# A change to a kernel

A Trainium2 kernel in raw Bass. Each change is traced through the code before it is run; then its result is given, and at the end why.

## The inputs

From the reference program:

~~~python
kernel_name = 'mk_adj_preln_d1_adj_r2_39692c'
_drawn_inputs = setup_inputs
def setup_inputs(seed: int=0):
    np.random.seed(seed)
    _w = jnp.asarray
    def _rec_inputs():
        import jax
        import jax.numpy as jnp
        _gk = jax.random.key(seed)
        x = -0.001547 + 1.001 * jax.random.normal(jax.random.fold_in(_gk, 1), (64, 128, 128), jnp.float32)
        _w = (1.0 + jnp.arange(128, dtype=jnp.float32)) ** (-0.5)
        _w = _w / _w.mean()
        _pij = jnp.clip(0.125 * _w[:, None] * _w[None, :], 0.0, 1.0)
        _a = jax.random.uniform(jax.random.fold_in(_gk, 2), (64, 128, 128)) < _pij
        _a = jnp.logical_or(_a, jnp.swapaxes(_a, -1, -2))
        _a = jnp.logical_or(_a, jnp.eye(128, dtype=bool))
        _af = _a.astype(jnp.float32)
        _af = _af * jax.random.uniform(jax.random.fold_in(_gk, 3), (64, 128, 128), jnp.float32, 0.05, 4.99997)
        adj = _af
        return (x, adj)
    x, adj = _rec_inputs()
    def _L0_gnn_setup():
        import jax, jax.numpy as jnp
        import numpy as np
        B, N, NAB, NF, NG = (8, 128, 128, 128, 64)
        CUTOFF = 5.0
        LN2 = float(np.log(2.0))
        def ssp(x):
            return jax.nn.softplus(x) - LN2
        key = jax.random.key(seed)
        ks = jax.random.split(key, 12)
        r = jax.random.normal(ks[0], (B, N, NAB), dtype=jnp.float32)
        e = jax.random.uniform(ks[1], (B, N, N), dtype=jnp.float32) * CUTOFF
        A = (jax.random.uniform(ks[2], (B, N, N)) < 0.3).astype(jnp.float32)
        s = 0.05
        W1 = jax.random.normal(ks[3], (NF, NG), dtype=jnp.float32) * s
        b1 = jnp.zeros((NF,), jnp.float32)
        W2 = jax.random.normal(ks[4], (NF, NF), dtype=jnp.float32) * s
        b2 = jnp.zeros((NF,), jnp.float32)
        Wa = jax.random.normal(ks[5], (NF, NAB), dtype=jnp.float32) * s
        Wd1 = jax.random.normal(ks[6], (NAB, NF), dtype=jnp.float32) * s
        bd1 = jnp.zeros((NAB,), jnp.float32)
        Wd2 = jax.random.normal(ks[7], (NAB, NAB), dtype=jnp.float32) * s
        bd2 = jnp.zeros((NAB,), jnp.float32)
        return {'r': r, 'e': e, 'A': A, 'W1': W1, 'b1': b1, 'W2': W2, 'b2': b2, 'Wa': Wa, 'Wd1': Wd1, 'bd1': bd1, 'Wd2': Wd2, 'bd2': bd2}
    _L0_gnn_all = _L0_gnn_setup()
    _L0_gnn_in = {k: v for k, v in _L0_gnn_all.items() if k in ('W1', 'b1', 'W2', 'b2', 'Wa', 'Wd1', 'bd1', 'Wd2', 'bd2')}
    del _L0_gnn_all
    return {'x': x, 'adj': adj, 'L0_gnn_W1': _L0_gnn_in['W1'], 'L0_gnn_b1': _L0_gnn_in['b1'], 'L0_gnn_W2': _L0_gnn_in['W2'], 'L0_gnn_b2': _L0_gnn_in['b2'], 'L0_gnn_Wa': _L0_gnn_in['Wa'], 'L0_gnn_Wd1': _L0_gnn_in['Wd1'], 'L0_gnn_bd1': _L0_gnn_in['bd1'], 'L0_gnn_Wd2': _L0_gnn_in['Wd2'], 'L0_gnn_bd2': _L0_gnn_in['bd2']}
def setup_inputs(seed=0):
    import zlib
    import numpy as np
    out = dict(_drawn_inputs(seed))
    spreads = {'L0_gnn_b1': (0.0, 0.1),
     'L0_gnn_b2': (0.0, 0.1),
     'L0_gnn_bd1': (0.0, 0.346),
     'L0_gnn_bd2': (0.0, 0.1)}
    factors = {}
    for name, (base, spread) in spreads.items():
        noise = np.random.default_rng([zlib.crc32(name.encode()), seed]).standard_normal(out[name].shape)
        drawn = base * np.exp(spread * noise) if base else spread * noise
        out[name] = jnp.asarray(drawn.astype(out[name].dtype))
    for name, factor in factors.items():
        out[name] = (out[name] * factor).astype(out[name].dtype)
    return out
~~~

## The kernel

This version passes the check below.

~~~python
import numpy as np
import concourse.bass as bass
from concourse import mybir
from contextlib import ExitStack
B, N, F, M = 64, 128, 128, 64
P = 128
ROWS_PER_TILE = 8
TILES = N // ROWS_PER_TILE
GROUPS = 4
ROWS = N // GROUPS
HALF = GROUPS * N
QUARTERS = 4
QT = TILES // QUARTERS
CUTOFF = 5.0
OFFSETS = np.arange(M, dtype=np.float32) * np.float32(CUTOFF / (M - 1))
WIDTH = OFFSETS[1] - OFFSETS[0]
COEFF = float(np.float32(-0.5) / (WIDTH * WIDTH))
LN2 = 0.6931471805599453
EXP_CEILING = 2.0 ** 60
SAFE_Z = 40.0
EPS = 1e-5
SLOT_Y, SLOT_HIDDEN, SLOT_X, SLOT_RF, SLOT_OUT = 2, 4, 10, 12, 14
SLOTS = [SLOT_Y, SLOT_HIDDEN, SLOT_X, SLOT_RF, SLOT_OUT]
STEP_STATS, STEP_NORM = 5, 7
STEP_EXP, STEP_CEILING, STEP_LN, STEP_SOFTPLUS = 5, 7, 9, 11
STEP_B2 = 3
FIRST_SLOTS = 2
def gnn_kernel(nc, x_t, adj_t, dist_rows, w1, w1_t, w2_t, wa_t, wd1_t, wd2_t, b1, b2, bd1, bd2,
               neg_offsets, selectors, identity, out_t):
    fp32 = mybir.dt.float32
    bf16 = mybir.dt.bfloat16
    fp32r = mybir.dt.float32r
    ALU = mybir.AluOpType
    ACT = mybir.ActivationFunctionType
    AX = mybir.AxisListType.X
    ctx = ExitStack()
    with ctx:
        def sb(name, shape, dt=fp32):
            return ctx.enter_context(nc.sbuf_tensor(name, shape, dt))
        def ps(name, shape):
            return ctx.enter_context(nc.psum_tensor(name, shape, fp32))
        def sem(name):
            return ctx.enter_context(nc.semaphore(name))
        w1_nat = sb("w1_nat", [P, M])
        w1_abs = sb("w1_abs", [P, M])
        w1_sb = sb("w1_sb", [P, F])
        w1_high = sb("w1_high", [P, F], fp32r)
        w1_low = sb("w1_low", [P, F], fp32r)
        w2_sb = sb("w2_sb", [P, F])
        wa_sb = sb("wa_sb", [P, F])
        wd1_sb = sb("wd1_sb", [P, F])
        wd2_sb = sb("wd2_sb", [P, F])
        b1_col = sb("b1_col", [P, 1])
        b1_shift = sb("b1_shift", [P, 1])
        bd1_col = sb("bd1_col", [P, 1])
        b2_all = sb("b2_all", [P, F])
        bd2_all = sb("bd2_all", [P, F])
        offs_col = sb("offs_col", [P, 1])
        half_col = sb("half_col", [P, 1])
        power_col = sb("power_col", [P, 1])
        sel_sb = sb("sel_sb", [3 * ROWS, TILES, P], bf16)
        ident = sb("ident", [P, P])
        z_bound = sb("z_bound", [P, 2])
        z_most = sb("z_most", [1, 1])
        z_safe = sb("z_safe", [1, 1], mybir.dt.int32)
        x_sb = sb("x_sb", [P, 2, F])
        adj_sb = sb("adj_sb", [P, 2, N])
        dist_in = sb("dist_in", [ROWS, 2, HALF])
        dist_rest = sb("dist_rest", [ROWS, HALF])
        dist_mid = sb("dist_mid", [ROWS, HALF], bf16)
        dist3 = sb("dist3", [3 * ROWS, 2, HALF], bf16)
        diag = sb("diag", [P, N, ROWS])
        stats = sb("stats", [P, 6])
        mean_var = sb("mean_var", [P, 2])
        var_eps = sb("var_eps", [P, 1])
        rstd = sb("rstd", [P, 1])
        xn = sb("xn", [P, F])
        xnt = sb("xnt", [P, N])
        rf = sb("rf", [P, 2, F])
        rf_b2 = sb("rf_b2", [P, F])
        x_bd2 = sb("x_bd2", [P, 4, F])
        y_sb = sb("y_sb", [P, F])
        yt = sb("yt", [P, N])
        zd = sb("zd", [P, N])
        soft_d = sb("soft_d", [P, N])
        hd = sb("hd", [P, N])
        out_sb = sb("out_sb", [P, F])
        sq = sb("sq", [P, 2, HALF])
        gauss = sb("gauss", [P, 2, HALF])
        parts = sb("parts", [P, 2, 2, HALF], fp32r)
        soft = sb("soft", [P, 2, 2 * HALF])
        h = sb("h", [P, 2, 2 * HALF])
        msg = sb("msg", [P, 4, 2, HALF])
        z_ps = ps("z_ps", [P, 2, 2 * HALF])
        dist_ps = ps("dist_ps", [P, HALF])
        filt_ps = ps("filt_ps", [P, 2, HALF])
        y_ps = ps("y_ps", [P, HALF])
        slot_ps = dist_ps[:, 0:P]
        first_ps = filt_ps[:, 0, 0:P]
        bound_ps = filt_ps[0:1, 1, 0:P]
        weights_in = sem("weights_in")
        batch_in = sem("batch_in")
        cleared = sem("cleared")
        own_step = sem("own_step")
        bound_ready = sem("bound_ready")
        bound_row = sem("bound_row")
        flag_set = sem("flag_set")
        diag_zeroed = sem("diag_zeroed")
        diag_set = sem("diag_set")
        dist_split = sem("dist_split")
        dist_ready = sem("dist_ready")
        sq_done = sem("sq_done")
        gauss_done = sem("gauss_done")
        high_done = sem("high_done")
        parts_done = sem("parts_done")
        z_ready = sem("z_ready")
        exp_done = sem("exp_done")
        clamp_done = sem("clamp_done")
        ln_done = sem("ln_done")
        h_done = sem("h_done")
        filt_ready = sem("filt_ready")
        msg_done = sem("msg_done")
        summed = sem("summed")
        y_done = sem("y_done")
        slot_ready = sem("slot_ready")
        slot_done = sem("slot_done")
        mean_done = sem("mean_done")
        var_ready = sem("var_ready")
        rstd_done = sem("rstd_done")
        xn_done = sem("xn_done")
        rf_b2_done = sem("rf_b2_done")
        soft_d_exp = sem("soft_d_exp")
        soft_d_cut = sem("soft_d_cut")
        soft_d_ln = sem("soft_d_ln")
        hd_done = sem("hd_done")
        out_written = sem("out_written")
        FILT_CREDIT, MSG_CREDIT, Y_CREDIT, OUT_CREDIT = 2, 8, 1, 32
        def slot_count(b, slot):
            return FIRST_SLOTS + len(SLOTS) * b + SLOTS.index(slot) + 1
        block = ctx.enter_context(nc.Block())
        LOADS = 16 * 3
        @block.sync
        def _(sp):
            def load(b, buf):
                sp.dma_start(dist_in[:, buf, :], dist_rows[:, b, :]).then_inc(batch_in, 16)
                sp.dma_start(x_sb[:, buf, :], x_t[:, b, :]).then_inc(batch_in, 16)
                sp.dma_start(adj_sb[:, buf, :], adj_t[:, b, :]).then_inc(batch_in, 16)
            def store(b, count):
                sp.wait_ge(slot_done, count)
                sp.dma_start(out_t[:, b, :], out_sb[:, :]).then_inc(out_written, 16)
            sp.sem_inc(out_written, OUT_CREDIT)
            load(0, 0)
            for dst, src in ((offs_col, neg_offsets), (w1_nat, w1), (w1_sb[0:M, :], w1_t), (w1_sb[M:2 * M, :], w1_t),
                             (b1_col, b1), (ident, identity), (sel_sb, selectors), (wa_sb, wa_t), (w2_sb, w2_t),
                             (b2_all, b2.partition_broadcast(P)), (bd2_all, bd2.partition_broadcast(P)),
                             (wd1_sb, wd1_t), (wd2_sb, wd2_t), (bd1_col, bd1)):
                sp.dma_start(dst[:], src).then_inc(weights_in, 16)
            sp.wait_ge(batch_in, LOADS)
            load(1, 1)
            sp.wait_ge(dist_split, 2)
            load(2, 0)
            with sp.Fori(1, B - 2) as b:
                sp.wait_ge(dist_split, b + 2)
                load(b + 2, b % 2)
                store(b - 1, slot_count(b, SLOT_OUT))
            for b in range(B - 2, B + 1):
                store(b - 1, slot_count(b, SLOT_OUT) if b < B else slot_count(B, SLOT_HIDDEN) + 1)
            sp.wait_ge(out_written, OUT_CREDIT + 16 * B)
        WEIGHTS = 16 * 14
        @block.gpsimd
        def _(pool):
            def split(b, buf):
                src = dist_in[:, buf, :]
                nc.gpsimd.tensor_copy(dist3[0:ROWS, buf, :], src)
                pool.drain()
                nc.gpsimd.tensor_tensor(dist_rest[:, :], src, dist3[0:ROWS, buf, :], ALU.subtract)
                pool.drain()
                nc.gpsimd.tensor_copy(dist_mid[:, :], dist_rest[:, :])
                pool.drain()
                nc.gpsimd.tensor_copy(dist3[ROWS:2 * ROWS, buf, :], dist_mid[:, :])
                nc.gpsimd.tensor_tensor(dist3[2 * ROWS:3 * ROWS, buf, :], dist_rest[:, :], dist_mid[:, :],
                                        ALU.subtract)
                pool.drain().then_inc(dist_split, 1)
            def set_diag(b, q):
                r = ROWS // QUARTERS
                blocks = diag[:, :, :].rearrange("p (c r) s -> p c (r s)", c=GROUPS)
                first = q * r * (ROWS + 1)
                to = blocks[:, :, first:first + (r - 1) * (ROWS + 1) + 1:ROWS + 1]
                a = adj_sb[:, b % 2, :].rearrange("p (c r) -> p c r", c=GROUPS)[:, :, q * r:(q + 1) * r]
                nc.gpsimd.tensor_tensor(to, a, a, ALU.mult).then_inc(diag_set, 1)
            def norm_help(b):
                nc.gpsimd.tensor_tensor(x_bd2[:, b % 4, :], x_sb[:, b % 2, :], bd2_all[:, :], ALU.add)
                pool.wait_ge(var_ready, b + 1)
                nc.gpsimd.tensor_tensor(rstd[:, :], var_eps[:, :], power_col[:, :], ALU.pow).then_inc(rstd_done, 1)
            def rf_by_b2(b, count):
                pool.wait_ge(slot_done, count)
                nc.gpsimd.tensor_tensor(rf_b2[:, :], rf[:, b % 2, :], b2_all[:, :], ALU.mult).then_inc(rf_b2_done, 1)
            pool.wait_ge(batch_in, LOADS)
            split(0, 0)
            nc.gpsimd.memset(diag[:, :, :], 0.0).then_inc(diag_zeroed, 1)
            pool.wait_ge(weights_in, WEIGHTS)
            pool.wait_ge(cleared, 4)
            norm_help(0)
            pool.wait_ge(diag_zeroed, 1)
            for q in range(QUARTERS):
                set_diag(0, q)
            rf_by_b2(0, FIRST_SLOTS)
            with pool.Fori(0, B) as b:
                with pool.If(b < B - 1):
                    pool.wait_ge(batch_in, LOADS * (b + 2))
                    split(b + 1, (b + 1) % 2)
                with pool.Else():
                    pool.sem_inc(dist_split, 1)
                for q in range(QUARTERS):
                    if q == 1:
                        norm_help(b + 1)
                    if q == 3:
                        rf_by_b2(b + 1, slot_count(b, SLOT_RF))
                    pool.wait_ge(summed, MSG_CREDIT + 2 * TILES * b + 2 * QT * (q + 1))
                    set_diag(b + 1, q)
        @block.vector
        def _(dve):
            dve.sem_inc(msg_done, FILT_CREDIT)
            dve.sem_inc(y_done, Y_CREDIT)
            nc.vector.memset(y_sb[:, :], 0.0).then_inc(cleared, 1)
            nc.vector.memset(x_bd2[:, 3, :], 0.0).then_inc(cleared, 1)
            nc.vector.memset(power_col[:, :], -0.5).then_inc(cleared, 1)
            nc.vector.memset(half_col[:, :], 0.5).then_inc(cleared, 1)
            def norm_stats(b):
                nc.vector.bn_stats(stats[:, :], x_sb[:, b % 2, :])
                dve.drain()
                nc.vector.bn_aggr(mean_var[:, :], stats[:, :]).then_inc(mean_done, 1)
                dve.wait_ge(mean_done, b + 1)
                nc.vector.tensor_scalar(var_eps[:, :], mean_var[:, 1:2], EPS, None, ALU.add).then_inc(var_ready, 1)
            def normalise(b):
                dve.wait_ge(rstd_done, b + 1)
                nc.vector.tensor_scalar(xn[:, :], x_sb[:, b % 2, :], mean_var[:, 0:1], rstd[:, 0:1],
                                        ALU.subtract, ALU.mult).then_inc(xn_done, 1)
            def take_x(src, count):
                dve.wait_ge(slot_ready, count)
                nc.vector.tensor_scalar(xnt[:, :], src, 0.0, None, ALU.max).then_inc(slot_done, 1)
            def take_rf(b, src, count):
                dve.wait_ge(slot_ready, count)
                nc.vector.tensor_copy(rf[:, b % 2, :], src).then_inc(slot_done, 1)
            def take_y(count):
                dve.wait_ge(slot_ready, count)
                nc.vector.tensor_copy(yt[:, :], slot_ps).then_inc(slot_done, 1)
            def take_hidden(count):
                dve.wait_ge(slot_ready, count)
                nc.vector.tensor_scalar(zd[:, :], slot_ps, bd1_col[:, 0:1], None, ALU.add).then_inc(slot_done, 1)
            def cut_hidden(turn):
                dve.wait_ge(soft_d_exp, turn)
                nc.vector.tensor_scalar(soft_d[:, :], soft_d[:, :], EXP_CEILING, None, ALU.min).then_inc(soft_d_cut, 1)
            def softplus_hidden(turn):
                dve.wait_ge(soft_d_ln, turn)
                nc.vector.scalar_tensor_tensor(out=hd[:, :], in0=zd[:, :], scalar=-LN2, in1=soft_d[:, :],
                                               op0=ALU.add, op1=ALU.max).then_inc(hd_done, 1)
            def take_out(b, count, written):
                dve.wait_ge(slot_ready, count)
                dve.wait_ge(out_written, written)
                nc.vector.tensor_tensor(out_sb[:, :], slot_ps, x_bd2[:, b % 4, :], ALU.add).then_inc(slot_done, 1)
            def slot(b, n):
                if n == SLOT_Y:
                    take_y(slot_count(b, n))
                if n == SLOT_HIDDEN:
                    take_hidden(slot_count(b, n))
                if n == SLOT_X:
                    take_x(slot_ps, slot_count(b, n))
                if n == SLOT_RF:
                    take_rf(b + 1, slot_ps, slot_count(b, n))
                if n == SLOT_OUT:
                    take_out(b + 3, slot_count(b, n), 16 * b + 16)
            def between(b, n):
                if n == STEP_STATS:
                    dve.wait_ge(dist_split, b + 2)
                    norm_stats(b + 1)
                if n == STEP_NORM:
                    normalise(b + 1)
                if n == STEP_CEILING:
                    cut_hidden(b + 1)
                if n == STEP_SOFTPLUS:
                    softplus_hidden(b + 1)
            def clamp(tile, buf):
                dve.wait_ge(exp_done, tile + 1)
                nc.vector.tensor_scalar(soft[:, buf, :], soft[:, buf, :], EXP_CEILING, None, ALU.min).then_inc(clamp_done, 1)
            def split_high(tile, buf):
                dve.wait_ge(gauss_done, tile + 1)
                for u in range(2):
                    own_half = slice(u * M, (u + 1) * M)
                    nc.vector.tensor_copy(parts[own_half, buf, u, :], gauss[own_half, buf, :]).then_inc(high_done, 1)
            def split_low(tile, buf):
                for u in range(2):
                    own_half, other = slice(u * M, (u + 1) * M), slice((1 - u) * M, (2 - u) * M)
                    dve.wait_ge(high_done, 2 * tile + u + 1)
                    last = nc.vector.tensor_tensor(parts[other, buf, u, :], gauss[own_half, buf, :],
                                                   parts[own_half, buf, u, :].bitcast(fp32), ALU.subtract)
                last.then_inc(parts_done, 1)
            def messages(t, b, n):
                buf = n % 4
                slot(b, n)
                for u in range(2):
                    if u == 1:
                        split_high(t + 3, (n + 1) % 2)
                    dve.wait_ge(filt_ready, 2 * t + u + 1)
                    dve.wait_ge(summed, 2 * t + u + 1)
                    nc.vector.tensor_tensor(msg[:, buf, u, :].rearrange("p (c f) -> p c f", c=GROUPS),
                                            filt_ps[:, u, :].rearrange("p (c f) -> p c f", c=GROUPS),
                                            rf[:, b % 2, None, :].broadcast_to([P, GROUPS, F]),
                                            ALU.mult).then_inc(msg_done, 1)
            def take_sum(b):
                dve.wait_ge(summed, MSG_CREDIT + 2 * TILES * (b + 1))
                nc.vector.tensor_copy(y_sb[:, :], y_ps[:, 0:F]).then_inc(y_done, 1)
            steps = [0]
            def own(instruction):
                steps[0] += 1
                instruction.then_inc(own_step, 1)
                dve.wait_ge(own_step, steps[0])
            dve.wait_ge(batch_in, LOADS)
            norm_stats(0)
            dve.wait_ge(weights_in, WEIGHTS)
            own(nc.vector.tensor_copy(w1_high[:, :], w1_sb[:, :]))
            own(nc.vector.tensor_tensor(w1_low[:, :], w1_sb[:, :], w1_high[:, :].bitcast(fp32), ALU.subtract))
            own(nc.vector.scalar_tensor_tensor(out=w1_abs[:, :], in0=w1_nat[:, :], scalar=-1.0, in1=w1_nat[:, :],
                                               op0=ALU.mult, op1=ALU.max))
            own(nc.vector.scalar_tensor_tensor(out=z_bound[:, 1:2], in0=b1_col[:, :], scalar=-1.0, in1=b1_col[:, :],
                                               op0=ALU.mult, op1=ALU.max))
            own(nc.vector.tensor_reduce(z_bound[:, 0:1], w1_abs[:, :], AX, ALU.add))
            nc.vector.tensor_tensor(z_bound[:, 0:1], z_bound[:, 0:1], z_bound[:, 1:2], ALU.add).then_inc(bound_ready, 1)
            own(nc.vector.tensor_scalar(b1_shift[:, :], b1_col[:, :], -LN2, None, ALU.add))
            dve.wait_ge(bound_row, 1)
            own(nc.vector.tensor_reduce(z_most[:, :], bound_ps, AX, ALU.max))
            nc.vector.tensor_scalar(z_safe[:, :], z_most[:, :], SAFE_Z, None, ALU.is_le).then_inc(flag_set, 1)
            split_high(0, 0)
            split_low(0, 0)
            split_high(1, 1)
            split_low(1, 1)
            normalise(0)
            take_x(first_ps, 1)
            take_rf(0, first_ps, 2)
            dve.wait_ge(z_ready, 1)
            split_high(2, 0)
            split_low(2, 0)
            dve.wait_ge(flag_set, 1)
            safe = dve.value_load(z_safe[0:1, 0:1], min_val=0, max_val=1)
            with dve.If(safe > 0):
                with dve.Fori(0, B) as b:
                    for n in range(TILES):
                        t = b * TILES + n
                        messages(t, b, n)
                        split_low(t + 3, (n + 1) % 2)
                        between(b, n)
                    take_sum(b)
            with dve.Else():
                clamp(0, 0)
                with dve.Fori(0, B) as b:
                    for n in range(TILES):
                        t = b * TILES + n
                        buf = n % 2
                        dve.wait_ge(ln_done, t + 1)
                        nc.vector.scalar_tensor_tensor(out=h[:, buf, :], in0=z_ps[:, buf, :], scalar=b1_shift[:, 0:1],
                                                       in1=soft[:, buf, :], op0=ALU.add, op1=ALU.max).then_inc(h_done, 1)
                        clamp(t + 1, 1 - buf)
                        messages(t, b, n)
                        split_low(t + 3, 1 - buf)
                        between(b, n)
                    take_sum(b)
            take_y(slot_count(B, SLOT_Y))
            take_hidden(slot_count(B, SLOT_HIDDEN))
            cut_hidden(B + 1)
            softplus_hidden(B + 1)
            take_out(B - 1, slot_count(B, SLOT_HIDDEN) + 1, 16 * B + 16)
        @block.scalar
        def _(act):
            def square(tile, buf):
                act.wait_ge(dist_ready, tile + 1)
                nc.scalar.activation(sq[:, buf, :], dist_ps[:, :], ACT.Square, bias=offs_col[:, 0:1]).then_inc(sq_done, 1)
            def gaussians(tile, buf):
                act.wait_ge(sq_done, tile + 1)
                nc.scalar.activation(gauss[:, buf, :], sq[:, buf, :], ACT.Exp, scale=COEFF).then_inc(gauss_done, 1)
            def exp_z(tile, buf):
                act.wait_ge(z_ready, tile + 1)
                nc.scalar.activation(soft[:, buf, :], z_ps[:, buf, :], ACT.Exp, bias=b1_col[:, 0:1]).then_inc(exp_done, 1)
            def exp_hidden(count):
                act.wait_ge(slot_done, count)
                nc.scalar.activation(soft_d[:, :], zd[:, :], ACT.Exp).then_inc(soft_d_exp, 1)
            def ln_hidden(turn):
                act.wait_ge(soft_d_cut, turn)
                nc.scalar.activation(soft_d[:, :], soft_d[:, :], ACT.Ln, bias=half_col[:, 0:1],
                                     scale=0.5).then_inc(soft_d_ln, 1)
            def between(b, n):
                if n == STEP_EXP:
                    exp_hidden(slot_count(b, SLOT_HIDDEN))
                if n == STEP_LN:
                    ln_hidden(b + 1)
            nc.scalar.preload_act_table_set("natural_log_exp_and_others")
            act.wait_ge(cleared, 4)
            act.wait_ge(weights_in, WEIGHTS)
            square(0, 0)
            gaussians(0, 0)
            square(1, 1)
            gaussians(1, 1)
            act.wait_ge(parts_done, 1)
            square(2, 0)
            gaussians(2, 0)
            act.wait_ge(flag_set, 1)
            safe = act.value_load(z_safe[0:1, 0:1], min_val=0, max_val=1)
            exp_z(0, 0)
            with act.If(safe > 0):
                with act.Fori(0, B) as b:
                    for n in range(TILES):
                        t = b * TILES + n
                        buf = n % 2
                        act.wait_ge(exp_done, t + 1)
                        nc.scalar.activation(h[:, buf, :], soft[:, buf, :], ACT.Ln, bias=half_col[:, 0:1],
                                             scale=0.5).then_inc(h_done, 1)
                        square(t + 3, 1 - buf)
                        exp_z(t + 1, 1 - buf)
                        gaussians(t + 3, 1 - buf)
                        between(b, n)
            with act.Else():
                with act.Fori(0, B) as b:
                    for n in range(TILES):
                        t = b * TILES + n
                        buf = n % 2
                        act.wait_ge(clamp_done, t + 1)
                        nc.scalar.activation(soft[:, buf, :], soft[:, buf, :], ACT.Ln, bias=half_col[:, 0:1],
                                             scale=0.5).then_inc(ln_done, 1)
                        square(t + 3, 1 - buf)
                        exp_z(t + 1, 1 - buf)
                        gaussians(t + 3, 1 - buf)
                        between(b, n)
            exp_hidden(slot_count(B, SLOT_HIDDEN))
            ln_hidden(B + 1)
        @block.tensor
        def _(pe):
            def broadcast(tile, n, parity):
                nc.tensor.matmul(dist_ps[:, :], sel_sb[:, n, :], dist3[:, parity, :], start=True, stop=True).then_inc(dist_ready, 1)
            def filter1(tile, buf):
                pe.wait_ge(parts_done, tile + 1)
                for w, first in ((w1_high, True), (w1_low, False)):
                    for u in range(2):
                        last = nc.tensor.matmul(z_ps[:, buf, u * HALF:(u + 1) * HALF], w[:, :], parts[:, buf, u, :],
                                                start=first, stop=not first)
                last.then_inc(z_ready, 1)
            def filter2(t, b, n, buf):
                pe.wait_ge(h_done, t + 1)
                for u in range(2):
                    if u == 1:
                        if n in SLOTS:
                            pe.wait_ge(slot_done, slot_count(b, n))
                        else:
                            pe.wait_ge(sq_done, t + 4)
                        if n + 4 == TILES:
                            pe.wait_ge(dist_split, b + 2)
                        broadcast(t + 4, (n + 4) % TILES, (b + (n + 4) // TILES) % 2)
                    pe.wait_ge(msg_done, 2 * t + u + 1)
                    for c in range(GROUPS):
                        k = u * HALF + c * N
                        last = nc.tensor.matmul(filt_ps[:, u, c * F:(c + 1) * F], h[:, buf, k:k + N], w2_sb[:, :],
                                                start=True, stop=True)
                    last.then_inc(filt_ready, 1)
            def add_up(t, n):
                for u in range(2):
                    pe.wait_ge(msg_done, FILT_CREDIT + 2 * t + u + 1)
                    for c in range(GROUPS):
                        last = nc.tensor.matmul(y_ps[c * ROWS:(c + 1) * ROWS, 0:F], diag[:, c * ROWS + 2 * n + u, :],
                                                msg[:, n % 4, u, c * F:(c + 1) * F],
                                                start=n == 0 and u == 0, stop=n == TILES - 1 and u == 1)
                    last.then_inc(summed, 1)
            def add_b2(b):
                pe.wait_ge(rf_b2_done, b + 1)
                pe.wait_ge(diag_set, QUARTERS * (b + 1))
                blocks = diag[:, :, :].rearrange("p (c r) s -> p c (r s)", c=GROUPS)
                for c in range(GROUPS):
                    nc.tensor.matmul(y_ps[c * ROWS:(c + 1) * ROWS, 0:F], blocks[:, c, 0:ROWS * ROWS:ROWS + 1],
                                     rf_b2[:, :], start=False, stop=False)
            def transpose_y():
                nc.tensor.transpose(slot_ps, y_sb[:, :], ident[:, :]).then_inc(slot_ready, 1)
            def hidden(count):
                pe.wait_ge(slot_done, count)
                nc.tensor.matmul(slot_ps, wd1_sb[:, :], yt[:, :], start=True, stop=True).then_inc(slot_ready, 1)
            def transpose_x(b, to):
                pe.wait_ge(xn_done, b + 1)
                nc.tensor.transpose(to, xn[:, :], ident[:, :]).then_inc(slot_ready, 1)
            def project(to, count):
                pe.wait_ge(slot_done, count)
                nc.tensor.matmul(to, xnt[:, :], wa_sb[:, :], start=True, stop=True).then_inc(slot_ready, 1)
            def output(turn):
                pe.wait_ge(hd_done, turn)
                nc.tensor.matmul(slot_ps, hd[:, :], wd2_sb[:, :], start=True, stop=True).then_inc(slot_ready, 1)
            def slot(b, n):
                if n == SLOT_Y:
                    pe.wait_ge(y_done, Y_CREDIT + b)
                    transpose_y()
                if n == SLOT_HIDDEN:
                    hidden(slot_count(b, SLOT_Y))
                if n == SLOT_X:
                    transpose_x(b + 1, slot_ps)
                if n == SLOT_RF:
                    project(slot_ps, slot_count(b, SLOT_X))
                if n == SLOT_OUT:
                    output(b + 1)
            pe.sem_inc(summed, MSG_CREDIT)
            pe.wait_ge(cleared, 4)
            pe.wait_ge(weights_in, WEIGHTS)
            pe.wait_ge(dist_split, 1)
            broadcast(0, 0, 0)
            pe.wait_ge(bound_ready, 1)
            nc.tensor.matmul(bound_ps, z_bound[:, 0:1], ident[:, :], start=True, stop=True).then_inc(bound_row, 1)
            for tile in (1, 2):
                pe.wait_ge(sq_done, tile)
                broadcast(tile, tile, 0)
            transpose_x(0, first_ps)
            project(first_ps, 1)
            filter1(0, 0)
            filter1(1, 1)
            pe.wait_ge(sq_done, 3)
            broadcast(3, 3, 0)
            pe.wait_ge(slot_done, FIRST_SLOTS)
            pe.wait_ge(flag_set, 1)
            with pe.Fori(0, B) as b:
                for n in range(TILES):
                    t = b * TILES + n
                    buf = n % 2
                    if n in SLOTS:
                        pe.wait_ge(sq_done, t + 4)
                        slot(b, n)
                    filter2(t, b, n, buf)
                    filter1(t + 2, buf)
                    if n == 1:
                        pe.wait_ge(y_done, Y_CREDIT + b)
                    if n % QT == 1:
                        pe.wait_ge(diag_set, QUARTERS * b + n // QT + 1)
                    if n == STEP_B2:
                        add_b2(b)
                    if n % 2 == 1:
                        add_up(t - 1, n - 1)
                        add_up(t, n)
            pe.wait_ge(y_done, Y_CREDIT + B)
            transpose_y()
            hidden(slot_count(B, SLOT_Y))
            pe.wait_ge(slot_done, slot_count(B, SLOT_HIDDEN))
            output(B + 1)
def kernel(x, adj, L0_gnn_W1, L0_gnn_b1, L0_gnn_W2, L0_gnn_b2, L0_gnn_Wa, L0_gnn_Wd1, L0_gnn_bd1, L0_gnn_Wd2, L0_gnn_bd2):
    import ml_dtypes
    import concourse.bacc as bacc
    from concourse.bass_utils import run_bass_kernel_spmd
    rows = adj.reshape(B, GROUPS, ROWS, N).transpose(2, 0, 1, 3).reshape(ROWS, B, HALF)
    sel = np.zeros((3, ROWS, TILES, 2, M), np.float32)
    for r in range(ROWS):
        sel[:, r, r // 2, r % 2, :] = 1.0
    arrays = {
        "x_t": x.transpose(1, 0, 2), "adj_t": adj.transpose(2, 0, 1), "dist_rows": rows,
        "w1": L0_gnn_W1, "w1_t": L0_gnn_W1.T, "w2_t": L0_gnn_W2.T, "wa_t": L0_gnn_Wa.T,
        "wd1_t": L0_gnn_Wd1.T, "wd2_t": L0_gnn_Wd2.T,
        "b1": L0_gnn_b1.reshape(P, 1), "b2": L0_gnn_b2, "bd1": L0_gnn_bd1.reshape(P, 1), "bd2": L0_gnn_bd2,
        "neg_offsets": np.tile(-OFFSETS, 2).reshape(P, 1),
        "selectors": sel.reshape(3 * ROWS, TILES, P).astype(ml_dtypes.bfloat16),
        "identity": np.eye(P, dtype=np.float32),
    }
    arrays = {k: np.ascontiguousarray(v) for k, v in arrays.items()}
    nc = bacc.Bacc("TRN2", target_bir_lowering=False, num_devices=1)
    args = [nc.dram_tensor(k, v.shape, mybir.dt.from_np(v.dtype), kind="ExternalInput").ap() for k, v in arrays.items()]
    out_t = nc.dram_tensor("out_t", (P, B, F), mybir.dt.float32, kind="ExternalOutput").ap()
    gnn_kernel(nc, *args, out_t)
    got = run_bass_kernel_spmd(nc, [arrays], core_ids=[0]).results[0]["out_t"]
    return np.ascontiguousarray(got.transpose(1, 0, 2))
~~~

## The check

Each version is built for the chip and then run in the instruction-level simulator with its race detector on. The run must end, and the outputs must be finite and agree with the reference within bounds. A version can fail by a data race, a semaphore race, a deadlock, NaN or inf, wrong values, a read of memory that it has not written, or a refusal by the build. The simulator fills memory that was never written with NaN and refuses most reads of bytes that still belong to an earlier tile.

## Change 1, to the kernel above

~~~diff
--- before.py
+++ after.py
@@ -11,6 +11,7 @@
 HALF = GROUPS * N
 QUARTERS = 4
 QT = TILES // QUARTERS
+SUM_TILES = 4
 CUTOFF = 5.0
 OFFSETS = np.arange(M, dtype=np.float32) * np.float32(CUTOFF / (M - 1))
 WIDTH = OFFSETS[1] - OFFSETS[0]
@@ -23,7 +24,7 @@
 SLOTS = [SLOT_Y, SLOT_HIDDEN, SLOT_X, SLOT_RF, SLOT_OUT]
 STEP_STATS, STEP_NORM = 5, 7
 STEP_EXP, STEP_CEILING, STEP_LN, STEP_SOFTPLUS = 5, 7, 9, 11
-STEP_B2 = 3
+STEP_B2 = 7
 FIRST_SLOTS = 2
 def gnn_kernel(nc, x_t, adj_t, dist_rows, w1, w1_t, w2_t, wa_t, wd1_t, wd2_t, b1, b2, bd1, bd2,
                neg_offsets, selectors, identity, out_t):
@@ -90,7 +91,7 @@
         parts = sb("parts", [P, 2, 2, HALF], fp32r)
         soft = sb("soft", [P, 2, 2 * HALF])
         h = sb("h", [P, 2, 2 * HALF])
-        msg = sb("msg", [P, 4, 2, HALF])
+        msg = sb("msg", [P, 2 * SUM_TILES, 2, HALF])
         z_ps = ps("z_ps", [P, 2, 2 * HALF])
         dist_ps = ps("dist_ps", [P, HALF])
         filt_ps = ps("filt_ps", [P, 2, HALF])
@@ -134,7 +135,7 @@
         soft_d_ln = sem("soft_d_ln")
         hd_done = sem("hd_done")
         out_written = sem("out_written")
-        FILT_CREDIT, MSG_CREDIT, Y_CREDIT, OUT_CREDIT = 2, 8, 1, 32
+        FILT_CREDIT, MSG_CREDIT, Y_CREDIT, OUT_CREDIT = 2, 4 * SUM_TILES, 1, 32
         def slot_count(b, slot):
             return FIRST_SLOTS + len(SLOTS) * b + SLOTS.index(slot) + 1
         block = ctx.enter_context(nc.Block())
@@ -296,7 +297,7 @@
                                                    parts[own_half, buf, u, :].bitcast(fp32), ALU.subtract)
                 last.then_inc(parts_done, 1)
             def messages(t, b, n):
-                buf = n % 4
+                buf = n % (2 * SUM_TILES)
                 slot(b, n)
                 for u in range(2):
                     if u == 1:
@@ -464,7 +465,7 @@
                     pe.wait_ge(msg_done, FILT_CREDIT + 2 * t + u + 1)
                     for c in range(GROUPS):
                         last = nc.tensor.matmul(y_ps[c * ROWS:(c + 1) * ROWS, 0:F], diag[:, c * ROWS + 2 * n + u, :],
-                                                msg[:, n % 4, u, c * F:(c + 1) * F],
+                                                msg[:, n % (2 * SUM_TILES), u, c * F:(c + 1) * F],
                                                 start=n == 0 and u == 0, stop=n == TILES - 1 and u == 1)
                     last.then_inc(summed, 1)
             def add_b2(b):
@@ -527,15 +528,14 @@
                         slot(b, n)
                     filter2(t, b, n, buf)
                     filter1(t + 2, buf)
-                    if n == 1:
+                    if n == SUM_TILES - 1:
                         pe.wait_ge(y_done, Y_CREDIT + b)
-                    if n % QT == 1:
+                    if n % SUM_TILES == SUM_TILES - 1:
                         pe.wait_ge(diag_set, QUARTERS * b + n // QT + 1)
-                    if n == STEP_B2:
-                        add_b2(b)
-                    if n % 2 == 1:
-                        add_up(t - 1, n - 1)
-                        add_up(t, n)
+                        if n == STEP_B2:
+                            add_b2(b)
+                        for k in range(SUM_TILES):
+                            add_up(t - SUM_TILES + 1 + k, n - SUM_TILES + 1 + k)
             pe.wait_ge(y_done, Y_CREDIT + B)
             transpose_y()
             hidden(slot_count(B, SLOT_Y))
~~~

### Trace

1. The diff, hunk by hunk.
 - `SUM_TILES = 4` is new.
 - `STEP_B2` moves from 3 to 7, which alters where `add_b2` reads `diag` and `rf_b2` and adds into `y_ps`.
 - `msg` grows from 4 tile slots to 8.
 - `MSG_CREDIT` goes from 8 to 16. It is used on `summed` by PE, DVE and Pool.
 - `messages` writes slot `n % 8`, and `add_up` reads slot `n % 8`.
 - In the PE loop, sums run at n = 3, 7, 11, 15 in groups of four tiles. The `y_done` wait moves to n = 3, the `diag_set` wait moves to the same four steps, and `add_b2` sits inside the block.

2. Space. `msg` takes 8*2*512*4 = 32 KiB per partition, up from 16. The other large tensors are `diag` 16, `soft` 8, `h` 8, `parts` 8, `sq` 4, `gauss` 4, `sel_sb` 4 and `dist_in` 4. With the small ones the total is about 108 KiB. The Trainium skill's page on SBUF gives about 208 KiB usable, so this closes. PSUM allocation is unchanged.

3. Indices. `TILES` is 16 and 16 % 8 = 0, so `n % 8` equals `t % 8` across batches. The group at n = 3 calls `add_up(t-3, 0)` up to `add_up(t, 3)`; the group at n = 15 covers 12 to 15. Every tile is added exactly once. `start` is true only at n = 0, u = 0, the first matmul of each of the four `c` partition groups. `stop` lies at n = 15, u = 1.

4. Can a message overwrite a slot still being read? `dve.wait_ge(summed, 2 * t + u + 1)` with a credit of 16 gives, for t = 8, u = 0, a need of 17, which is the first sum of tile 0. That sum read slot 0, u = 0, the same bytes about to be written. For t = 20, u = 1 the need is 42, so 26 real sums, ending with tile 12, u = 1, and 12 % 8 = 20 % 8 = 4. The credit matches the depth.

5. Can the larger group deadlock PE against DVE? At n = 3, PE waits for `msg_done` 2 + 8 = 10, the second half of message 3. That message needs `filt_ready` 8, issued by `filter2(3)` before the group. Between its halves stands `split_high(6)`, which needs `gauss_done` 7. The broadcast of tile 6 was issued in `filter2` at t = 2, and `exp_z(4)` ahead of the gaussian needs `filter1(4)`, also issued at t = 2. The group steps 3, 7, 11 and 15 are not in `SLOTS`, so no transpose stands between. At n = 15, `filter1(17)` needs `parts_done` 18, which comes from `split_low(17)` at DVE tile 14. `take_sum` then waits for 16 + 32(b+1), exactly reached by the group. No cycle appears here.

6. Is `y_ps` restarted too soon? `take_sum(b-1)` increments `y_done` to 1 + b, and PE waits for `Y_CREDIT + b` at n = 3 before the `start` matmul. This closes on `if n == SUM_TILES - 1:`.

7. Does each sum see its own diagonal entries? The wait at n = 3 is 4b + 1, at n = 7 it is 4b + 2, at n = 11 4b + 3, at n = 15 4b + 4. Tiles 0..3 read rows 0..7 of each group, which is quarter 0, since `r = ROWS // QUARTERS` is 8. The read after write is ordered.

8. Now the reverse direction on `diag`: when may Pool replace a quarter with the next batch? The line is `pool.wait_ge(summed, MSG_CREDIT + 2 * TILES * b + 2 * QT * (q + 1))`, then `set_diag(b + 1, q)`. For b = 0, q = 0 the need is 16 + 0 + 8 = 24. PE reaches 24 with `add_up(3, 3)`, u = 1, in the group at n = 3. From then on Pool may write rows 0..7 of all four groups with the squares of batch 1.

9. Who still needs quarter 0 of batch 0 at that time? `add_up` does not. `add_b2(0)` reads `blocks[:, c, 0:ROWS * ROWS:ROWS + 1]`, which is flat positions 0, 33, ..., 1023, all 32 diagonal entries of each group. `set_diag` with q = 0 writes flat positions 0, 33, ..., 231 of each group. Eight of the 32 columns are the same bytes.

10. Before the change `add_b2` stood at n = 3, ahead of `add_up(2)` and `add_up(3)`. Count 8 of the batch's sums therefore came from a matmul behind `add_b2` on the PE, whose matmuls complete in program order by the skill's TensorE page. After the change the group at n = 3 carries the sums to 24, and `add_b2(0)` is issued only at n = 7.

11. Does some other wait hold Pool back until n = 7? Pool's trip b = 0 starts with `batch_in >= LOADS * 2`, then `split(1, 1)`, then the `summed` wait, then the write. `load(1, 1)` is issued as soon as the first loads land. Neither depends on PE steps 4 to 7. `norm_help(b + 1)`, which waits for `var_ready` from DVE step 5, comes at q = 1, after the q = 0 write.

12. Does a PE wait order the read instead? `add_b2` waits for `rf_b2_done >= b + 1`, produced in the previous trip, and `diag_set >= QUARTERS * (b + 1)`, which is 4 for b = 0. The four writes of batch 0 satisfy it, and the write of batch 1 raises it to 5. The `>=` neither forbids 5 nor waits for it. Pool write and PE read of quarter 0 have no order either way.

13. The same occurs for a middle trip, b = 30: Pool may write after `summed` reaches 16 + 960 + 8 = 984, while `add_b2(30)` follows at n = 7. In the last trip, b = 63, `set_diag(64, 0)` still writes the quarter. Quarter 1 needs 16 sums, reached only by the group at n = 7 behind `add_b2`, so only quarter 0 is exposed.

14. Effect on values: with four PE tiles between the releasing sum and the read, Pool would usually finish first. The b2 term for a quarter of the destination rows would then use the next batch's squares. `L0_gnn_b2` has spread 0.1, so the term is not zero. Values would be finite and wrong too.

15. `rf_b2` itself: `rf_by_b2(b + 1, ...)` comes at q = 3, after the q = 2 wait for 24 sums of the batch, issued behind `add_b2`. That buffer closes.

16. Weighing: shapes, space, credits and progress close. The unordered pair is Pool's `set_diag(b + 1, 0)` against PE's `add_b2(b)` on the quarter 0 diagonal of `diag`. It is missing an ordering on every schedule, already at b = 0. Wrong values would follow from the same fault but are met only at comparison, after the race detector. The forecast is a data race.

Verdict before the run: it fails with a data race (chance of passing: 3 in 100).

### Result

The version failed with a data race.

~~~text
RaceCondition: Single-core race (core 0)
READ(diag) without proper synchronization with prior op WRITE(diag) which is Pool instruction #24, but this READ is only synchronized with Pool instructions through #23.
Prior Instruction I-214 :  PL TensorTensor out=[dt.float32@diag_set:[[4096, 128], [1024, 4], [33, 8]]] in=[dt.float32@adj_sb_set:R[Pool_tmp_223][[256, 128], [32, 4], [1, 8]], dt.float32@adj_sb_set:R[Pool_tmp_223][[256, 128], [32, 4], [1, 8]]] op=AluOpType.mult  update:S[diag_set]++1
Current Instruction I-2066 :  PE Matmult wait:S[diag_set]>=R[PE_tmp_2063] out=[dt.float32@y_ps_set:[[512, 32], [1, 128]]] in=[dt.float32@rf_b2_set:[[128, 128], [1, 128]], dt.float32@diag_set:[[4096, 128], [33, 32]]] start_tensor_calc=False stop_tensor_calc=False tile_size=(128, 32) tile_position=(0, 0) 
~~~

## Trying a fix

Steps 8 to 12 found this. I-214, Pool #24, is `set_diag(b + 1, q)` writing `[33, 8]`; I-2066 is the `[33, 32]` read of `add_b2`, ordered only through #23. `add_b2` must follow tile 0's `start` and precede the eighth sum, so it belongs inside the first group.

~~~diff
--- before.py
+++ after.py
@@ -25,5 +25,5 @@
 STEP_STATS, STEP_NORM = 5, 7
 STEP_EXP, STEP_CEILING, STEP_LN, STEP_SOFTPLUS = 5, 7, 9, 11
-STEP_B2 = 7
+STEP_B2 = 3
 FIRST_SLOTS = 2
 def gnn_kernel(nc, x_t, adj_t, dist_rows, w1, w1_t, w2_t, wa_t, wd1_t, wd2_t, b1, b2, bd1, bd2,
@@ -533,8 +533,8 @@
                     if n % SUM_TILES == SUM_TILES - 1:
                         pe.wait_ge(diag_set, QUARTERS * b + n // QT + 1)
-                        if n == STEP_B2:
-                            add_b2(b)
                         for k in range(SUM_TILES):
                             add_up(t - SUM_TILES + 1 + k, n - SUM_TILES + 1 + k)
+                            if n == STEP_B2 and k == 1:
+                                add_b2(b)
             pe.wait_ge(y_done, Y_CREDIT + B)
             transpose_y()
~~~

`add_b2` now follows the sums of tiles 0 and 1 and precedes those of 2 and 3, the kernel's former order of additions. The count of 24 for b = 0 comes from a later matmul, so Pool's quarter 0 write is ordered. Its waits need only Pool's previous trip, released by the batch before, so no cycle arises. The deeper `msg` ring keeps its credit of 16; a race hidden behind the first is the remaining risk. Chance of passing: 94 in 100.

The patched version passed the check.

The run confirms that both hunks together pass, though not on a chip; neither was tested alone. This is a cure: the groups of four, the eight slots and the credit of 16 stay, and only the move of `STEP_B2` to 7 is given up. "it belongs inside the first group" holds only with Pool's wait as it stands. Making Pool's quarter 0 write wait for 16 sums of the batch was another place to mend, not run.

## Why change 1 failed

Pool may write quarter q of `diag` for the next batch once `summed` reaches the count in `set_diag`'s preceding wait, so every PE read of that quarter has to be issued no later than the matmul that reaches it, unless another wait holds the write back until the read is done. The `>=` wait on `diag_set` in `add_b2` orders the read after this batch's writes, but not before the next batch's. Before the change, the place of `add_b2` ahead of tiles 2 and 3 gave that second order.

A chip would be exposed too: the skill's overview says engines synchronize only through semaphores, so next-batch squares could enter the b2 term (not run).

The trace in hindsight. Steps 8 to 12 decided it. The recounts hold: 16 + 960 + 8 = 984 for b = 30, 42 - 16 = 26 sums for t = 20, and 8 of 32 columns shared. The result settles the missing order between the Pool write and the PE read. It does not settle step 14's wrong values, which were not observed. The patched version keeps the eight message slots, the credit of 16 and the groups of four, so the simulator accepts what steps 2 to 6 closed.

To carry over. When reads of a buffer are moved later in a loop, or the sums whose count releases that buffer are regrouped, find the exact instruction that reaches the releasing count and check that every read, including an all-quarters read such as `add_b2`, is issued no later than it on the same in-order engine, or that another wait orders the write after the read.
